# A change to a kernel

A Trainium2 kernel in raw Bass. Each change is traced through the code before it is run; then its result is given, and at the end why.

## The inputs

From the reference program:

~~~python
kernel_name = 'mk_flamingo_gated_d1_seqx_r4_9af99c'
~~~

The reference program's inputs, by name, type and shape:

~~~text
x: float32 [8, 256, 256]
ctx_1024: float32 [8, 120, 256]
g_xattn: float32 [1]
g_ffn: float32 [1]
L0_xattn_W: float32 [256, 256]
L0_xattn_b: float32 [256]
L0_ffn_expert_sel: float32 [64, 256]
L0_ffn_keys: float32 [64, 256, 128]
L0_ffn_values: float32 [64, 128, 256]
~~~

## The kernel

This version passes the check below. Parts that the changes do not touch are left out, as marked.

~~~python
from contextlib import ExitStack
import concourse.bass as bass
from concourse import mybir
from concourse.bass import ds
F32 = mybir.dt.float32
BF16 = mybir.dt.bfloat16
I32 = mybir.dt.int32
U32 = mybir.dt.uint32
ALU = mybir.AluOpType
ACT = mybir.ActivationFunctionType
AX = mybir.AxisListType
P = 128
EPS = 1e-5
TABLES = "natural_log_exp_and_others"
class At:
    def __init__(self, offset, register=None, step=0):
        self.offset, self.register, self.step = offset, register, step
    def __add__(self, n):
        return At(self.offset + n, self.register, self.step)
    def __sub__(self, n):
        return self + -n
    @property
    def value(self):
        return self.offset if self.register is None else self.register * self.step + self.offset
    def div(self, n):
        return At(self.offset // n, self.register, self.step // n)
    def mod(self, n):
        return self.offset % n
def after(engine, semaphore, count, each=1):
    if not isinstance(count, At):
        count = At(count)
    if count.register is None and count.offset <= 0:
        return
    engine.wait_ge(semaphore, count.value * each)
def flamingo_block(nc, x, ctx, g_xattn, g_ffn, w_q, b_q, expert_sel, keys, values, out):
    B, S, D = x.shape
    M = ctx.shape[1]
    E = expert_sel.shape[0]
    F = keys.shape[2]
    K = 4
    N = B * S
    C = D // P
    T = N // P
    TB = S // P
    MS = M + E
    OS = D + E
    W = D + 1
    Q = 4
    H = P // Q
    PITCH = P + N
    NOWHERE = float(1 << 20)
    FR = 2
    FE = 16
# ... lines 54 to 69 stand in the diff
    ADDED = (1, 3, 6, 8, 10, 12, 14)
    LATE = 24
# ... lines 72 to 78 stand in the diff
    out_tiles = out.rearrange("b (p s) d -> p b s d", p=P)
    x_slots = nc.dram_tensor("x_slots", [E * PITCH, W], F32).ap()
    slot_blocks = x_slots.rearrange("(e b r) w -> e b (r w)", e=E, r=FR)
    y_rows = nc.dram_tensor("y_rows", [N * K, D], F32).ap()
    y_tiles = y_rows.rearrange("(t p k) d -> p t (k d)", p=P, k=K)
    with ExitStack() as stack:
        def sb(name, shape, dt=F32):
            return stack.enter_context(nc.sbuf_tensor(name, shape, dt))
        def sem(name):
            return stack.enter_context(nc.semaphore(name))
        bank = stack.enter_context(nc.psum_tensor("bank", [P, 8, 512], F32))
        keys_sb = sb("keys_sb", [P, E * C, F])
        values_sb = sb("values_sb", [P, E, D])
# ... lines 92 to 94 left out
        late_values = values_sb[:].rearrange("p e d -> p (e d)")[:, (E - LATE) * D:]
# ... lines 96 to 105 left out
        hidT = shared[:, 0:2 * RING * P].rearrange("p (u n) -> p u n", u=2 * RING)
        routing = sb("routing", [P, Q * C * F])
        keys_now = [shared[:, 2 * RING * P:2 * RING * P + Q * C * F].rearrange("p (a f) -> p a f", a=Q),
                    routing[:].rearrange("p (a f) -> p a f", a=Q)]
        values_now = sb("values_now", [P, 2, Q, D])
# ... lines 111 to 114 left out
        result_at = by_place[:, 0:TILES + REST * V].bitcast(U32)
# ... lines 116 to 122 left out
        gate_neg = sb("gate_neg", [P, 1])
        ident = sb("ident", [P, P])
        eps_col = sb("eps_col", [P, 1])
        ones_bf = sb("ones_bf", [P, P], BF16)
# ... lines 127 to 137 stand in the diff
        ln1 = sb("ln1", [P, T])
        rstd1 = sb("rstd1", [P, T])
        xT = sb("xT", [P, 2 * RING, D])
        top_dot = sb("top_dot", [P, T])
# ... lines 142 to 153 left out
        quad_out = chosen[:].rearrange("p t k e -> p (t k e)").bitcast(F32).rearrange("p (n f) -> p n f", f=F)
        picked = routing[:, 0:2 * K * E].rearrange("p (t k e) -> p t k e", t=2, k=K)
        own_dot, logit, odds, score = (
            routing[:, (K + n) * 2 * E:(K + n + 1) * 2 * E].rearrange("p (t e) -> p t e", t=2) for n in range(4))
# ... lines 158 to 172 stand in the diff
        rest_rows = sb("rest_rows", [1, SPARE - Q * QUADS], I32)
# ... lines 174 to 179 stand in the diff
        diag = values_sb[:].rearrange("p e d -> p (e d)")[:, 0:len(ADDED) * K * P].rearrange(
            "p (t k n) -> p t k n", t=len(ADDED), k=K)
        pX, pPT, pO, rank_ps = bank[:, 0, 0:D], bank[0:M, 5, 0:P], bank[:, 6, 0:OS], bank[:, 4, 0:E]
# ... lines 183 to 185 left out
        pSel, pBq = bank[:, 1, 256:256 + C * E], bank[:, 1, 0:C]
        def pT(i): return bank[:, i, :]
        def pH(i): return bank[:, (3, 6, 7)[i], 0:2 * P]
# ... lines 189 to 196 stand in the diff
        ident_ok, ident_zero, ones_ok, consts_ok, g_exp, g_own, tanh_ok = (
            sem(n) for n in ("ident_ok", "ident_zero", "ones_ok", "consts_ok", "g_exp", "g_own", "tanh_ok"))
        sel_own, sel_ok, sel_T, selT_ok, bq_T, wsum_ok, bq_ok = (
            sem(n) for n in ("sel_own", "sel_ok", "sel_T", "selT_ok", "bq_T", "wsum_ok", "bq_ok"))
        c_T, c_Tc, c_M, c_Mc, c_B, c_Bc, c_S, c_Sc = (
            sem(f"c_{n}") for n in ("T", "Tc", "M", "Mc", "B", "Bc", "S", "Sc"))
        a_stats, a_var, a_ln, a_std, a_rstd, a_st, a_stc = (
            sem(f"a_{n}") for n in ("stats", "var", "ln", "std", "rstd", "st", "stc"))
        a_T, a_Tc, a_S, a_dot, a_max, a_exp, a_PT, a_PTc, a_inv, a_O, a_x2 = (
            sem(f"a_{n}") for n in ("T", "Tc", "S", "dot", "max", "exp", "PT", "PTc", "inv", "O", "x2"))
        b_own, b_u, b_stats, b_var, b_ln, b_rstd, b_odds, b_score, b_top, b_at, b_hot = (
            sem(f"b_{n}") for n in ("own", "u", "stats", "var", "ln", "rstd", "odds", "score", "top", "at", "hot"))
# ... lines 209 to 226 stand in the diff
            return 0 <= t < T
        own_tiles = [t for t in range(T) if t not in ADDED]
        ALONE_LAST = 3
# ... lines 230 to 234 left out
        def unit_of_batch(b):
            return next(n for n, (first, last) in enumerate(units) if first <= b < last)
        def group_of_tile(t):
            return next(n for n, (first, last) in enumerate(groups) if first <= t < last)
# ... lines 239 to 267 stand in the diff
                used_i[0:1, 1:2], engines=[eng.engine], min_val=0, max_val=REST * V,
                skip_runtime_bounds_check_because="it follows from a sum over experts of ceil((count - P) / H)")[1][0]
        def block_experts(eng, quad, quads):
            experts = nc.values_load_multi_w_load_instructions(
                expert_of[0:1, ds((quad.value) * Q, Q * quads)], engines=[eng.engine], min_val=0, max_val=E - 1,
                skip_runtime_bounds_check_because="they are sums over one expert's number at most")[1]
            return [experts[Q * n:Q * n + Q] for n in range(quads)]
# ... lines 275 to 281 left out
        def _(sp):
# ... lines 283 to 303 left out
            def late_keys_in(first, last):
                sp.dma_start(keys_sb[:, first * C:last * C, :], k_src[:, first * C:last * C, :]).then_inc(late_in, 16)
            def late_values_in(first, last):
                sp.dma_start(values_sb[:, first:last, :], v_src[:, first:last, :]).then_inc(late_in, 16)
            sp.wait_ge(padding_ok, 2)
            for e in range(0, E, FE):
                sp.dma_start(slot_blocks[e:e + FE, 0:P // FR, :].rearrange("e b w -> b e w"),
                             padding[P // 4:P - P // 4].rearrange("b (e w) -> b e w", e=1).broadcast_to([P // FR, FE, FR * W])
                             ).then_inc(padded, 16)
            def rows_at(table, count):
                return nc.values_load_multi_w_load_instructions(
                    table, engines=[sp.engine], min_val=0, max_val=E * PITCH - P,
                    skip_runtime_bounds_check_because="they are slots of the expert or the padding in front")[1]
            def buffer_free(p):
# ... lines 318 to 338 stand in the diff
                        load_last(t, at_rows[e])
                        e += 1
                    else:
                        load_blocks(t, at_rows[q:q + Q])
                        q += Q
            late_keys_in(FREE_KEYS, E)
# ... lines 345 to 358 stand in the diff
                turn_alone(first)
            sp.wait_ge(r_first, 2)
            sp.wait_ge(r_table, 1)
# ... lines 362 to 364 left out
            def turn(p, quad):
                at_rows = rows_at(rest_rows[0:1, ds(((quad - QUADS).value) * Q, Q * V)], Q * V)
# ... lines 367 to 379 left out
            for t in range(T):
                after(sp, yg_in[t % 4], t // 4, 16)
                sp.dma_start(yg[:, t, :], y_tiles[:, t, :]).then_inc(yg_in[t % 4], 16)
            sp.wait_ge(out_done, 16 * (B + 1))
        @block.gpsimd
        def _(pool):
            pool.memset(ident[:], 0.0).then_inc(ident_zero, 1)
            pool.wait_ge(ident_zero, 1)
            pool.affine_select(out=ident[:], in_=ident[:], compare_op=ALU.not_equal, fill=1.0, base=0,
                               pattern=[[-1, P]], channel_multiplier=1).then_inc(ident_ok, 1)
            pool.memset(eps_col[:], EPS).then_inc(consts_ok, 1)
            pool.memset(ones_bf[:], 1.0).then_inc(ones_ok, 1)
# ... lines 392 to 398 stand in the diff
            pool.affine_select(out=before[:], in_=ones_bf[:], compare_op=ALU.is_gt, fill=0.0, base=0,
                               pattern=[[1, P]], channel_multiplier=-1).then_inc(consts_ok, 1)
            pool.affine_select(out=from_[:], in_=ones_bf[:], compare_op=ALU.is_ge, fill=0.0, base=0,
                               pattern=[[-1, P]], channel_multiplier=1).then_inc(consts_ok, 1)
            iota(result_row[:].rearrange("p (t k) -> p t k", k=K), [[P * K, T], [1, K]],
                 channel_multiplier=K).then_inc(consts_ok, 1)
# ... lines 405 to 412 stand in the diff
                pool.wait_ge(p_rows, 2 * (t + 1))
                pool.wait_ge(p_pos, t + 1)
                for k in range(K):
                    pool.indirect_dma_start(
                        x_slots, bass.IndirectOffsetOnAxis(ap=pos_i[:, t * K + k:t * K + k + 1].bitcast(U32), axis=0),
                        rows[:, t % RB * K + k, :], None,
# ... lines 419 to 426 stand in the diff
            for p in range(TILES // 2):
                scatter_results(p)
            used = rest_used(pool)
# ... lines 430 to 433 left out
        def _(pe):
            def context_T(n):
# ... lines 436 to 438 left out
                for c in range(C):
                    for b in range(2):
                        mm = pe.transpose(ctx_ps[:, c * PAIR + b * M:c * PAIR + (b + 1) * M],
# ... lines 442 to 579 left out
            for s in range(FIRST, T + 3):
# ... lines 581 to 595 left out
                if s in STAT_T:
                    stat_T(STAT_T[s])
                if s in CONTEXT_T:
# ... lines 599 to 633 stand in the diff
                after(pe, e_keys, quad + 1, Q)
                for c in range(C):
                    for a in range(Q):
                        at = c * P + a * H
                        mm = pe.matmul(pQ(ring)[a * H:(a + 1) * H, :], xgT[:, 2 * ring + u, at:at + H],
                                       keys_now[quad.mod(2)][:, a, c * F:(c + 1) * F], start=c == 0, stop=c == C - 1,
# ... lines 640 to 646 stand in the diff
                                 start=True, stop=True)
            def result_quad(u, ring, bank_of, quad):
                after(pe, e_values, quad + 1, Q)
                for a in range(Q):
                    mm = pe.matmul(pY(bank_of)[a * H:(a + 1) * H, u * D:(u + 1) * D],
# ... lines 652 to 697 stand in the diff
                after(pe, e_Tc, p + 1, 2)
                for u in range(V):
                    mm = hidden_quad(u, 0, quad + u)
                mm.then_inc(e_H, 2)
                after(pe, e_h, p + 1, 2)
                for u in range(V):
                    mm = result_quad(u, 0, 0, quad + u)
                mm.then_inc(e_Y, 2)
            rest_turns(pe, turn, used)
            pe.transpose(bank[0:M, 0, 0:P], ident[:, 0:M], ident[:]).then_inc(experts_done, 1)
# ... lines 708 to 717 left out
        def _(act):
# ... lines 719 to 839 left out
            for s in range(FIRST, T + 3):
# ... lines 841 to 857 left out
                if s - 1 in CONTEXT_T:
                    context_T(CONTEXT_T[s - 1])
                if s in STAT_T:
# ... lines 861 to 897 stand in the diff
            def turn(p, quad):
                rows_out(p, 0)
                results_out(p, 0)
            rest_turns(act, turn, used)
            for b in range(B):
                for t in range(TB * b, TB * (b + 1)):
                    if t in ADDED:
                        act.wait_ge(y_sum, ADDED.index(t) + 1)
                        act.copy(xs[:, t, :], pSum(ADDED.index(t) % 2)).then_inc(y_added, 1)
# ... lines 907 to 915 left out
        def _(dve):
# ... lines 917 to 1040 left out
            for s in range(FIRST, T + 3):
# ... lines 1042 to 1044 left out
                    row(s - 2)
                if live(s - 3):
                    picks(s - 3)
                if live(s - 2):
# ... lines 1049 to 1054 stand in the diff
                    best_at(s - 2)
                    choose(s - 2)
                if live(s - 1):
                    behind_attention(s - 1)
# ... lines 1059 to 1061 left out
            def own(*instructions):
                for ins in instructions:
                    ins.then_inc(r_own, 1)
                counted[0] += len(instructions)
                dve.wait_ge(r_own, counted[0])
            dve.wait_ge(r_count, 1)
            dve.tensor_scalar(alone_rows[:], rank_ps[0:1, 0:ALONE], float(-P), None, ALU.add).then_inc(r_first, 1)
            dve.tensor_scalar(mixed_rows[:, :, 0:GE], rank_ps[0:1, ALONE:E].rearrange("p (n u) -> p n u", u=GE),
# ... lines 1070 to 1146 stand in the diff
                experts = block_experts(dve, quad, V)
                keep_places(p)
                for u in range(V):
# ... lines 1150 to 1155 left out
            dve.tensor_scalar(gate, gate, gate_neg[:, 0:1], None, ALU.mult).then_inc(gates_ok, 1)
            dve.wait_ge(gates_ok, 1)
# ... lines 1158 to 1191 left out
~~~

## The check

Each version is built for the chip and then run in the instruction-level simulator with its race detector on. The run must end, and the outputs must be finite and agree with the reference within bounds. A version can fail by a data race, a semaphore race, a deadlock, NaN or inf, wrong values, a read of memory that it has not written, or a refusal by the build. The simulator fills memory that was never written with NaN and refuses most reads of bytes that still belong to an earlier tile.

## Change 1, to the kernel above

~~~diff
--- before.py
+++ after.py
@@ -54,16 +54,19 @@
     RB = 5
     R = 10
     ALONE = 40
-    MIXED = "eeqeeqeeeqeeqeeqe" * 2
+    EARLY = 6
+    EARLY_T = 12
+    MIXED = "eeeeqeeeeeqeee" * 2
     GROUPS = 2
-    TILES = ALONE + len(MIXED)
-    QUADS = MIXED.count("q")
+    TILES = EARLY + ALONE + len(MIXED)
+    QUADS = EARLY + MIXED.count("q")
     GE, GQ = (MIXED.count(kind) // GROUPS for kind in "eq")
     V = 2
-    REST = 25
+    REST = 30
     RING = 3
     PAIRS = R // 2
     UNITS = N * K // H - Q * Q
+    PLACES = UNITS + Q * EARLY
     SPARE = Q * (QUADS + REST * V)
     PAIR = 2 * M
     PT = 2 * TB
@@ -72,7 +75,7 @@
     FREE_KEYS, FREE_VALUES = 56, (50, 61)
     LATE_LOADS = 5
     assert (D, M <= P, F, C, TB, E, N * K) == (2 * P, True, P, 2, 2, 64, 8192)
-    assert R == PAIRS * V and TILES % 2 == 0 and REST % PAIRS == 0 and Q * (QUADS + REST * V) >= UNITS
+    assert R == PAIRS * V and TILES % 2 == 0 and REST % PAIRS == 0 and SPARE >= PLACES and EARLY % 2 == 0
     assert ALONE + MIXED.count("e") == E and E - LATE >= ALONE and ALONE % R == 0 and MIXED[:2] == "ee"
     assert MIXED == MIXED[:len(MIXED) // GROUPS] * GROUPS
     x_batches = x.rearrange("b (p s) d -> p b (s d)", p=P)
@@ -127,11 +130,12 @@
         before = sb("before", [P, P], BF16)
         upto = sb("upto", [P, P], BF16)
         from_ = sb("from_", [P, P], BF16)
-        iota_f = sb("iota_f", [P, UNITS])
+        iota_f = sb("iota_f", [P, PLACES])
         region_bf = sb("region_bf", [1, 2, E], BF16)
         over_col = sb("over_col", [E, 1])
+        early_at = sb("early_at", [E, 1])
         expert_col = sb("expert_col", [E, 1])
-        block_off = sb("block_off", [1, UNITS])
+        block_off = sb("block_off", [1, PLACES])
         result_row = sb("result_row", [P, T * K])
         stats1 = sb("stats1", [P, T, 6])
         mv1 = sb("mv1", [P, T, 2])
@@ -158,15 +162,21 @@
         pos_i = sb("pos_i", [P, T * K], I32)
         on_diag = sb("on_diag", [E, E])
         end_at = sb("end_at", [E, 1])
-        count_i = sb("count_i", [E, 2], I32)
-        units_f = sb("units_f", [E, 1])
-        units_bf = sb("units_bf", [E, 1], BF16)
+        count_i = sb("count_i", [E, 4], I32)
+        units_f = sb("units_f", [E, 2])
+        early_f = sb("early_f", [E, 1])
+        units_bf = sb("units_bf", [E, 2], BF16)
         unit_end = sb("unit_end", [E, 1])
         unit_start = sb("unit_start", [E, 1])
+        late_base = sb("late_base", [E, 1])
+        late_end = sb("late_end", [E, 1])
+        late_start = sb("late_start", [E, 1])
         lead = sb("lead", [E, 1])
-        done = sb("done", [E, UNITS])
-        unit_of = sb("unit_of", [E, UNITS])
-        row_f = sb("row_f", [1, UNITS])
+        lead_from = sb("lead_from", [E, 1])
+        done, unit_of = (routing[0:E, n * PLACES:(n + 1) * PLACES] for n in range(2))
+        row_f = sb("row_f", [1, PLACES])
+        early_rows = sb("early_rows", [1, Q * EARLY], I32)
+        early_experts = sb("early_experts", [1, Q * EARLY], I32)
         alone_rows = sb("alone_rows", [1, ALONE], I32)
         mixed_rows = sb("mixed_rows", [1, GROUPS, GE + Q * GQ], I32)
         expert_of = sb("expert_of", [1, SPARE], I32)
@@ -174,6 +184,8 @@
         used_i = sb("used_i", [1, 2], I32)
         turns_i = sb("turns_i", [1, 1], I32)
         xg = rows[:, 0:R, :]
+        keys_early = late_values[:, 0:2 * Q * C * F].rearrange("p (n a f) -> p n a f", n=2, a=Q)
+        assert 2 * Q * C * F <= (FREE_VALUES[0] - E + LATE) * D
         y_sb = rows[:, R:2 * R, 0:D]
         xgT = xT
         yg = keys_sb[:].rearrange("p (t a) f -> p t (a f)", t=T)
@@ -189,8 +201,8 @@
         def pY(i): return bank[:, 4 + i, :]
         def pQ(i): return bank[:, (6, 7, 3)[i], 2 * P:2 * P + F]
         def pSum(i): return bank[:, 6 + i, 0:D]
-        end_ps, total_ps = bank[0:E, 5, 2 * UNITS:2 * UNITS + 1], bank[0:1, 5, 2 * UNITS + 4:2 * UNITS + 5]
-        lead_ps, expert_ps = (bank[0:1, 5, n * UNITS:(n + 1) * UNITS] for n in (0, 1))
+        end_ps, total_ps = bank[0:E, 5, PLACES:PLACES + 2], bank[0:E, 5, PLACES + 4:PLACES + 6]
+        lead_ps, expert_ps = bank[0:1, 5, 0:PLACES], bank[0:1, 4, E:E + PLACES]
         ctx_in = [sem(f"ctx_in{i}") for i in range(B // 2)]
         x_in = [sem(f"x_in{i}") for i in range(B)]
         wq_in, bq_in, sel_in, g_in, weights_in = (sem(f"{n}_in") for n in ("wq", "bq", "sel", "g", "weights"))
@@ -209,18 +221,19 @@
         p_R, p_picked, p_pos, p_row, p_rows = (sem(f"p_{n}") for n in ("R", "picked", "pos", "row", "rows"))
         scattered = [sem(f"scattered{i}") for i in range(RB)]
         padding_ok, padded, late_in = sem("padding_ok"), sem("padded"), sem("late_in")
-        r_count, r_own, r_first, r_units, r_end, r_unit, r_block, r_table, gates_ok = (
-            sem(n) for n in ("r_count", "r_own", "r_first", "r_units", "r_end", "r_unit", "r_block", "r_table",
-                             "gates_ok"))
+        r_count, r_own, r_first, r_units, r_end, r_unit, r_block, r_early, r_table, gates_ok = (
+            sem(n) for n in ("r_count", "r_own", "r_first", "r_units", "r_end", "r_unit", "r_block", "r_early",
+                             "r_table", "gates_ok"))
+        r_landed = sem("r_landed")
         e_Q, e_Qc = sem("e_Q"), sem("e_Qc")
-        xg_in, first_in = [sem(f"xg_in{i}") for i in range(PAIRS)], sem("first_in")
+        xg_in = [sem(f"xg_in{i}") for i in range(PAIRS)]
         e_T, e_Tc, e_H, e_h, e_Y, e_y, e_at, e_keys, e_values = (
             sem(f"e_{n}") for n in ("T", "Tc", "H", "h", "Y", "y", "at", "keys", "values"))
         y_out = [sem(f"y_out{i}") for i in range(PAIRS)]
         yg_in = [sem(f"yg_in{i}") for i in range(4)]
         experts_done, diag_ok, y_sum, y_added, y_mixed, out_done = (
             sem(n) for n in ("experts_done", "diag_ok", "y_sum", "y_added", "y_mixed", "out_done"))
-        CONSTS = 11
+        CONSTS = 12
         TABLE = 4
         block = stack.enter_context(nc.Block())
         def live(t):
@@ -239,29 +252,36 @@
         FIRST = 5
         CONTEXT_T, CONTEXT_M, CONTEXT_BS, STAT_T = {8: 3}, {5: 3, 9: 4}, {6: 3, 10: 4}, {6: 3, 10: 4}
         def kind_of(t):
-            return "e" if t < ALONE else MIXED[t - ALONE] if t < TILES else "q"
+            if t < EARLY or t >= TILES:
+                return "q"
+            return "e" if t < EARLY + ALONE else MIXED[t - EARLY - ALONE]
         def expert_at(t):
             return sum(kind_of(s) == "e" for s in range(t))
         def quad_at(t):
             return sum(kind_of(s) == "q" for s in range(t))
         quad_tiles = [t for t in range(TILES) if kind_of(t) == "q"]
-        assert all(t // 2 < u // 2 for t, u in zip(quad_tiles, quad_tiles[1:]))
+        assert all(t // 2 < u // 2 for t, u in zip(quad_tiles[EARLY - 1:], quad_tiles[EARLY:]))
+        EARLY_PAIRS = EARLY // 2
+        def place_in(t):
+            return (t + Q) % R
         def slots_in(p):
             def landed(pair):
-                return sum(16 if kind_of(t) == "e" else 16 * Q for t in (2 * pair, 2 * pair + 1) if t)
+                return sum(16 if kind_of(t) == "e" else 16 * Q for t in (2 * pair, 2 * pair + 1))
             return At(sum(landed(n) for n in range(p.mod(PAIRS), p.offset + 1, PAIRS)), p.register, 2 * 16 * Q)
         def rows_by(p):
-            return min(p + 2 + (p > 1), TILES // 2)
+            return min(p + 2 + (p > EARLY_PAIRS + 1), TILES // 2)
         def hidden_by(p):
-            return min(p + 1 + (p > 2), TILES // 2)
-        def parts_of(p):
-            return [slice(0, 1), slice(1, 2)] if p == 0 else [slice(0, 2)]
-        def place_of(part, ring, last=RING - 1):
-            return last if part.start else ring
+            return min(p + 1 + (p > EARLY_PAIRS + 2), TILES // 2)
         def begun(by, p):
-            return range(by(p - 1) if p or by is rows_by else 0, by(p))
+            return range(by(p - 1) if p > EARLY_PAIRS or by is rows_by else EARLY_PAIRS, by(p))
         def quads_of(p):
             return [(u, 2 * p + u) for u in range(2) if kind_of(2 * p + u) == "q"]
+        def early_block_experts(eng):
+            eng.wait_ge(r_early, 2)
+            experts = nc.values_load_multi_w_load_instructions(
+                early_experts[0:1, 0:Q * EARLY], engines=[eng.engine], min_val=0, max_val=E - 1,
+                skip_runtime_bounds_check_because="they are sums over one expert's number at most")[1]
+            return [experts[Q * n:Q * n + Q] for n in range(EARLY)]
         def rest_used(eng):
             eng.wait_ge(r_table, TABLE)
             return nc.values_load_multi_w_load_instructions(
@@ -318,21 +338,22 @@
                 after(sp, e_T, p - PAIRS + 1, 2)
                 after(sp, e_at, p - PAIRS + 1, 2)
             def load_last(t, first):
-                sp.dma_start(xg[:, t % R, :], x_slots[ds(first, P), :]).then_inc(xg_in[t % R // 2] if t else first_in, 16)
+                sp.dma_start(xg[:, place_in(t), :], x_slots[ds(first, P), :]).then_inc(xg_in[t % R // 2], 16)
             def load_blocks(t, firsts):
                 for a, first in enumerate(firsts):
-                    sp.dma_start(xg[a * H:(a + 1) * H, t % R, :], x_slots[ds(first, H), :]).then_inc(xg_in[t % R // 2], 16)
+                    sp.dma_start(xg[a * H:(a + 1) * H, place_in(t), :], x_slots[ds(first, H), :]).then_inc(xg_in[t % R // 2], 16)
             def turn_alone(first, at_rows=None):
                 at_rows = at_rows or rows_at(alone_rows[0:1, first:first + R], R)
                 for u in range(R):
-                    if u % 2 == 0:
-                        buffer_free(At((first + u) // 2))
-                    load_last(first + u, at_rows[u])
+                    t = EARLY + first + u
+                    if t % 2 == 0:
+                        buffer_free(At(t // 2))
+                    load_last(t, at_rows[u])
             def group_mixed(n):
                 at_rows = rows_at(mixed_rows[0:1, n, :], GE + Q * GQ)
                 e, q = 0, GE
                 each = len(MIXED) // GROUPS
-                for t in range(ALONE + n * each, ALONE + (n + 1) * each):
+                for t in range(EARLY + ALONE + n * each, EARLY + ALONE + (n + 1) * each):
                     if t % 2 == 0:
                         buffer_free(At(t // 2))
                     if kind_of(t) == "e":
@@ -345,14 +366,21 @@
             late_values_in(*FREE_VALUES)
             sp.wait_ge(a_S, T)
             late_keys_in(E - LATE, FREE_KEYS)
+            sp.wait_ge(padded, 16 * E // FE)
+            sp.wait_ge(r_early, 1)
+            blocks = rows_at(early_rows[0:1, 0:Q * EARLY], Q * EARLY)
+            for n in range(RB):
+                sp.wait_ge(scattered[n], 16 * K * len(range(n, EARLY_T + 1, RB)))
+            for t in range(EARLY):
+                load_blocks(t, blocks[Q * t:Q * t + Q])
             sp.wait_ge(a_O, T)
-            sp.wait_ge(padded, 16 * E // FE)
             sp.wait_ge(r_first, 1)
             first_rows = rows_at(alone_rows[0:1, 0:2 * R], 2 * R)
             for n in range(RB):
                 sp.wait_ge(scattered[n], 16 * K * len(range(n, T, RB)))
             for first in range(0, 2 * R, R):
                 turn_alone(first, first_rows[first:first + R])
+            sp.wait_ge(e_H, 2 * 2)
             late_values_in(E - LATE, FREE_VALUES[0])
             late_values_in(FREE_VALUES[1], E)
             for first in range(2 * R, ALONE, R):
@@ -392,7 +420,7 @@
             def iota(out, pattern, base=0, channel_multiplier=0):
                 return pool.iota(out, pattern=pattern, base=base, channel_multiplier=channel_multiplier,
                                  allow_small_or_imprecise_dtypes=True)
-            iota(iota_f[:], [[1, UNITS]]).then_inc(consts_ok, 1)
+            iota(iota_f[:], [[1, PLACES]]).then_inc(consts_ok, 1)
             iota(region_bf[:, 0, :], [[N, E]]).then_inc(consts_ok, 1)
             iota(region_bf[:, 1, :], [[P, E]], base=P).then_inc(consts_ok, 1)
             pool.wait_ge(ones_ok, 1)
@@ -405,8 +433,9 @@
             pool.affine_select(out=upto[:], in_=ones_bf[:], compare_op=ALU.is_ge, fill=0.0, base=0,
                                pattern=[[1, P]], channel_multiplier=-1).then_inc(consts_ok, 1)
             iota(over_col[:], [[0, 1]], base=P + P - (H - 1), channel_multiplier=PITCH).then_inc(consts_ok, 1)
+            iota(early_at[:], [[0, 1]], base=P + P - (H - 1), channel_multiplier=PITCH).then_inc(consts_ok, 1)
             iota(expert_col[:], [[0, 1]], channel_multiplier=1).then_inc(consts_ok, 1)
-            iota(block_off[:], [[-H, UNITS]], base=-P - H).then_inc(consts_ok, 1)
+            iota(block_off[:], [[-H, PLACES]], base=-P - H).then_inc(consts_ok, 1)
             last_slot = pool.to_reg(E * PITCH - 1)
             last_result = pool.to_reg(N * K - 1)
             for t in range(T):
@@ -419,8 +448,8 @@
                         bounds_check=last_slot, oob_is_err=False).then_inc(scattered[t % RB], 16)
             def scatter_results(p):
                 for t in (2 * p, 2 * p + 1):
-                    if p == 0 or t % 2 == 0:
-                        pool.wait_ge(e_y, t + 1 if p == 0 else 2 * (p + 1))
+                    if t % 2 == 0:
+                        pool.wait_ge(e_y, 2 * (p + 1))
                     pool.indirect_dma_start(
                         y_rows, bass.IndirectOffsetOnAxis(ap=result_at[:, t:t + 1], axis=0), y_sb[:, t % R, :], None,
                         bounds_check=last_result, oob_is_err=False).then_inc(y_out[p % PAIRS], 16)
@@ -599,35 +628,35 @@
                     context_T(CONTEXT_T[s])
             pe.wait_ge(p_picked, T)
             choices(T - 1, from_).then_inc(r_count, 1)
-            pe.wait_ge(r_units, 1)
+            pe.wait_ge(r_units, 2)
             pe.matmul(end_ps, upto[0:E, 0:E], units_bf[:], start=True, stop=True).then_inc(r_end, 1)
-            pe.matmul(total_ps, ones_bf[0:E, 0:1], units_bf[:], start=True, stop=True).then_inc(r_end, 1)
-            pe.wait_ge(r_unit, 1)
-            pe.matmul(lead_ps, lead[:], unit_of[:], start=True, stop=True).then_inc(r_block, 1)
-            pe.matmul(expert_ps, expert_col[:], unit_of[:], start=True, stop=True).then_inc(r_block, 1)
+            pe.matmul(total_ps, ones_bf[0:E, 0:E], units_bf[:], start=True, stop=True).then_inc(r_end, 1)
+            for n in range(2):
+                pe.wait_ge(r_unit, 2 * n + 2)
+                pe.matmul(lead_ps, lead[:], unit_of, start=n == 0, stop=False, skip_group_check=True).then_inc(r_block, 1)
+                pe.matmul(expert_ps, expert_col[:], unit_of, start=n == 0, stop=False,
+                          skip_group_check=True).then_inc(r_block, 1)
             pe.wait_ge(weights_in, 16 * 2 * (E - LATE) // 8)
-            def slots_T(p, ring, part=slice(0, 2)):
-                if part.start == 0 and part.stop == 1:
-                    pe.wait_ge(first_in, 16)
-                else:
-                    after(pe, xg_in[p.mod(PAIRS)], slots_in(p))
-                for u in range(part.start, part.stop):
+            def slots_T(p, ring):
+                after(pe, xg_in[p.mod(PAIRS)], slots_in(p))
+                for u in range(2):
                     for c in range(C):
-                        mm = pe.transpose(pT(place_of(part, ring))[:, u * D + c * P:u * D + (c + 1) * P],
-                                          xg[:, 2 * p.mod(PAIRS) + u, c * P:(c + 1) * P], ident[:])
-                mm.then_inc(e_T, part.stop - part.start)
-            def hidden(u, ring, expert, place):
+                        mm = pe.transpose(pT(ring)[:, u * D + c * P:u * D + (c + 1) * P],
+                                          xg[:, place_in(2 * p.mod(PAIRS) + u), c * P:(c + 1) * P], ident[:])
+                mm.then_inc(e_T, 2)
+            def hidden(u, ring, expert):
                 for c in range(C):
-                    mm = pe.matmul(pH(place)[:, u * P:(u + 1) * P], keys_sb[:, expert * C + c, :],
+                    mm = pe.matmul(pH(ring)[:, u * P:(u + 1) * P], keys_sb[:, expert * C + c, :],
                                    xgT[:, 2 * ring + u, c * P:(c + 1) * P], start=c == 0, stop=c == C - 1)
                 return mm
-            def hidden_quad(u, ring, quad):
+            def hidden_quad(u, ring, quad, keys_of=None):
                 after(pe, e_keys, quad + 1, Q)
+                keys_of = keys_now[quad.mod(2)] if keys_of is None else keys_of
                 for a in range(Q):
                     for c in range(C):
                         at = c * P + a * H
                         mm = pe.matmul(pH(ring)[:, u * P + a * H:u * P + (a + 1) * H],
-                                       keys_now[quad.mod(2)][:, a, c * F:(c + 1) * F],
+                                       keys_of[:, a, c * F:(c + 1) * F],
                                        xgT[:, 2 * ring + u, at:at + H], start=c == 0, stop=c == C - 1)
                 return mm
             def quad_rows(u, ring, quad):
@@ -640,7 +669,7 @@
                                        tile_position=(0, a * H))
                 mm.then_inc(e_Q, 1)
             def quad_turned(u, ring, quad):
-                after(pe, e_Qc, quad + 1)
+                after(pe, e_Qc, quad - EARLY + 1)
                 return pe.transpose(pH(ring)[:, u * P:(u + 1) * P], quad_out[:, quad.mod(2), :], ident[:])
             def result(u, ring, bank_of, expert):
                 return pe.matmul(pY(bank_of)[:, u * D:(u + 1) * D], hidT[:, 2 * ring + u, :], values_sb[:, expert, :],
@@ -652,46 +681,61 @@
                                    hidT[:, 2 * ring + u, a * H:(a + 1) * H], values_now[:, quad.mod(2), a, :],
                                    start=True, stop=True, tile_position=(0, a * H))
                 return mm
+            def early_hidden(p):
+                pe.wait_ge(e_Tc, 2 * p + 2)
+                for u in range(2):
+                    quad = 2 * p + u
+                    mm = hidden_quad(u, p, At(quad), keys_early[:, quad - 2, :, :] if quad in (2, 3) else None)
+                mm.then_inc(e_H, 2)
+            def early_results(p):
+                pe.wait_ge(e_h, 2 * p + 2)
+                after(pe, e_y, 2 * (p - 1))
+                for u in range(2):
+                    mm = result_quad(u, p, p % 2, At(2 * p + u))
+                mm.then_inc(e_Y, 2)
             pe.wait_ge(c_Mc, len(units))
             pe.wait_ge(r_table, TABLE)
-            pe.wait_ge(scattered[(T - 1) % RB], 16 * K * len(range((T - 1) % RB, T, RB)))
-            for n in range(4):
-                pe.matmul(bank[:, 7, 0:D], ident[:], values_sb[:, 0, :], start=True, stop=True)
-            def hidden_rows(n, part):
-                if n == ALONE // 2:
+            slots_T(At(0), 0)
+            slots_T(At(1), 1)
+            early_hidden(0)
+            slots_T(At(2), 2)
+            early_hidden(1)
+            early_results(0)
+            early_hidden(2)
+            early_results(1)
+            early_results(2)
+            def hidden_rows(n):
+                if n == (EARLY + ALONE) // 2:
                     pe.wait_ge(late_in, 16 * LATE_LOADS)
-                pe.wait_ge(e_Tc, 2 * n + part.stop)
+                pe.wait_ge(e_Tc, 2 * n + 2)
                 for u, t in quads_of(n):
                     quad_rows(u, n % RING, At(quad_at(t)))
-                for u in range(part.start, part.stop):
+                for u in range(2):
                     t = 2 * n + u
                     if kind_of(t) == "e":
-                        mm = hidden(u, n % RING, expert_at(t), place_of(part, n % RING))
+                        mm = hidden(u, n % RING, expert_at(t))
                 if not quads_of(n):
-                    mm.then_inc(e_H, part.stop - part.start)
+                    mm.then_inc(e_H, 2)
             def quads_turned(n):
                 for u, t in quads_of(n):
                     quad_turned(u, n % RING, At(quad_at(t))).then_inc(e_H, 2)
-            def results(p, part):
-                pe.wait_ge(e_h, 2 * p + part.stop)
-                after(pe, e_y, 2 * (p - 1) if p > 1 else 2 * p)
-                for u in range(part.start, part.stop):
+            def results(p):
+                pe.wait_ge(e_h, 2 * p + 2)
+                after(pe, e_y, 2 * (p - 1))
+                for u in range(2):
                     t = 2 * p + u
-                    mm = (result(u, p % RING, place_of(part, p % 2, 1), expert_at(t)) if kind_of(t) == "e" else
+                    mm = (result(u, p % RING, p % 2, expert_at(t)) if kind_of(t) == "e" else
                           result_quad(u, p % RING, p % 2, At(quad_at(t))))
-                mm.then_inc(e_Y, part.stop - part.start)
-            for part in parts_of(0):
-                slots_T(At(0), 0, part)
-            for p in range(TILES // 2):
+                mm.then_inc(e_Y, 2)
+            slots_T(At(EARLY_PAIRS), 0)
+            for p in range(EARLY_PAIRS, TILES // 2):
                 for n in begun(hidden_by, p):
-                    for part in parts_of(n):
-                        hidden_rows(n, part)
+                    hidden_rows(n)
                 for n in begun(rows_by, p):
                     slots_T(At(n), n % RING)
                 for n in begun(hidden_by, p):
                     quads_turned(n)
-                for part in parts_of(p):
-                    results(p, part)
+                results(p)
             used = rest_used(pe)
             def turn(p, quad):
                 slots_T(p, 0)
@@ -861,37 +905,49 @@
                     deviation(STAT_T[s])
                 if live(s - 1):
                     deviation_behind(s - 1)
-            def rows_out(p, ring, part=slice(0, 2)):
-                if part.stop == 1:
-                    act.wait_ge(e_T, 1)
-                else:
-                    after(act, e_T, p + 1, 2)
-                act.copy(xgT[:, 2 * ring + part.start:2 * ring + part.stop, :].rearrange("p u d -> p (u d)"),
-                         pT(place_of(part, ring))[:, part.start * D:part.stop * D]).then_inc(e_Tc, part.stop - part.start)
+            def rows_out(p, ring):
+                after(act, e_T, p + 1, 2)
+                act.copy(xgT[:, 2 * ring:2 * ring + 2, :].rearrange("p u d -> p (u d)"), pT(ring)).then_inc(e_Tc, 2)
             def quad_rows_out(quad, ring):
-                after(act, e_Q, quad + 1)
+                after(act, e_Q, quad - EARLY + 1)
                 act.copy(quad_out[:, quad.mod(2), :], pQ(ring)).then_inc(e_Qc, 1)
-            def results_out(p, bank_of, part=slice(0, 2)):
-                if part.stop == 1:
-                    act.wait_ge(e_Y, 1)
-                else:
-                    after(act, e_Y, p + 1, 2)
+            def results_out(p, bank_of):
+                after(act, e_Y, p + 1, 2)
                 after(act, y_out[p.mod(PAIRS)], p.div(PAIRS), 2 * 16)
                 n = 2 * p.mod(PAIRS)
-                act.copy(y_sb[:, n + part.start:n + part.stop, :],
-                         pY(place_of(part, bank_of, 1))[:, part.start * D:part.stop * D].rearrange("p (u d) -> p u d", d=D)
-                         ).then_inc(e_y, part.stop - part.start)
-            for part in parts_of(0):
-                rows_out(At(0), 0, part)
-            for p in range(TILES // 2):
+                act.copy(y_sb[:, n:n + 2, :], pY(bank_of).rearrange("p (u d) -> p u d", d=D)).then_inc(e_y, 2)
+            def early_values(quad):
+                for a, expert in enumerate(early_experts_of[quad]):
+                    act.copy(values_now[:, quad % 2, a, :],
+                             values_sb[:, ds(expert, 1), :].rearrange("p a n -> p (a n)")).then_inc(e_values, 1)
+            def rows_landed(t):
+                act.wait_ge(scattered[t % RB], 16 * K * len(range(t % RB, t + 1, RB)))
+            early_experts_of = early_block_experts(act)
+            act.wait_ge(weights_in, 16 * 2 * (E - LATE) // 8)
+            early_values(0)
+            early_values(1)
+            rows_out(At(0), 0)
+            rows_out(At(1), 1)
+            rows_out(At(2), 2)
+            rows_landed(EARLY_T)
+            results_out(At(0), 0)
+            early_values(2)
+            early_values(3)
+            rows_landed(EARLY_T + 1)
+            results_out(At(1), 1)
+            early_values(4)
+            early_values(5)
+            results_out(At(2), 0)
+            rows_landed(EARLY_T + 2)
+            rows_out(At(EARLY_PAIRS), 0)
+            for p in range(EARLY_PAIRS, TILES // 2):
                 for n in begun(hidden_by, p):
                     for u, t in quads_of(n):
                         quad_rows_out(At(quad_at(t)), n % RING)
                 rows_of = list(begun(rows_by, p))
                 for n in rows_of[:1]:
                     rows_out(At(n), n % RING)
-                for part in parts_of(p):
-                    results_out(At(p), p % 2, part)
+                results_out(At(p), p % 2)
                 for n in rows_of[1:]:
                     rows_out(At(n), n % RING)
             used = rest_used(act)
@@ -1049,6 +1105,11 @@
                     best(s - 2)
                 if live(s - 3):
                     places(s - 3)
+                if s - 3 == EARLY_T:
+                    dve.scalar_tensor_tensor(out=on_diag[:], in0=rank_ps[0:E, :], scalar=float(P - (H - 1)),
+                                             in1=ident[0:E, 0:E], op0=ALU.add, op1=ALU.mult).then_inc(r_landed, 1)
+                    dve.wait_ge(r_landed, 1)
+                    dve.tensor_reduce(early_at[0:ALONE], on_diag[0:ALONE, :], AX.X, ALU.add).then_inc(r_landed, 1)
                 if live(s):
                     highest(s)
                 if live(s - 2):
@@ -1070,77 +1131,101 @@
                               float(-P), None, ALU.add).then_inc(r_first, 1)
             own(dve.tensor_tensor(on_diag[:], rank_ps[0:E, :], ident[0:E, 0:E], ALU.mult))
             own(dve.tensor_reduce(end_at[:], on_diag[:], AX.X, ALU.add))
-            own(dve.tensor_scalar(count_i[:, 0:1], end_at[:], over_col[:, 0:1], 0.0, ALU.subtract, ALU.max))
-            own(dve.tensor_scalar(count_i[:, 1:2], count_i[:, 0:1], H.bit_length() - 1, None, ALU.logical_shift_right))
-            dve.tensor_copy(units_bf[:], count_i[:, 1:2]).then_inc(r_units, 1)
-            own(dve.tensor_copy(units_f[:], count_i[:, 1:2]),
+            dve.wait_ge(r_landed, 2)
+            own(dve.tensor_scalar(count_i[:, 0:1], end_at[:], over_col[:, 0:1], 0.0, ALU.subtract, ALU.max),
+                dve.tensor_scalar(count_i[:, 1:2], end_at[:], early_at[:, 0:1], 0.0, ALU.subtract, ALU.max))
+            own(dve.tensor_scalar(count_i[:, 2:4], count_i[:, 0:2], H.bit_length() - 1, None, ALU.logical_shift_right))
+            own(dve.tensor_copy(units_f[:], count_i[:, 2:4]))
+            own(dve.tensor_tensor(early_f[:], units_f[:, 0:1], units_f[:, 1:2], ALU.subtract))
+            dve.tensor_copy(units_bf[:, 0:1], early_f[:]).then_inc(r_units, 1)
+            dve.tensor_copy(units_bf[:, 1:2], units_f[:, 1:2]).then_inc(r_units, 1)
+            dve.wait_ge(r_end, 2)
+            own(dve.tensor_copy(unit_end[:], end_ps[:, 0:1]),
+                dve.tensor_tensor(unit_start[:], end_ps[:, 0:1], early_f[:], ALU.subtract))
+            own(dve.tensor_scalar(done, iota_f[0:E, :], unit_end[:, 0:1], None, ALU.is_ge),
+                dve.tensor_tensor(lead_from[:], unit_start[:], units_f[:, 1:2], ALU.subtract))
+            dve.scalar_tensor_tensor(out=lead[:], in0=lead_from[:], scalar=float(H), in1=end_at[:],
+                                     op0=ALU.mult, op1=ALU.add).then_inc(r_unit, 1)
+            dve.scalar_tensor_tensor(out=unit_of, in0=iota_f[0:E, :], scalar=unit_start[:, 0:1], in1=done,
+                                     op0=ALU.is_ge, op1=ALU.subtract).then_inc(r_unit, 1)
+            own(dve.tensor_scalar(late_base[:], total_ps[:, 0:1], float(Q * EARLY), None, ALU.max),
                 dve.memset(expert_of[:], 0), dve.memset(rest_rows[:], 0))
-            dve.wait_ge(r_end, 2)
-            own(dve.tensor_copy(unit_end[:], end_ps),
-                dve.tensor_tensor(unit_start[:], end_ps, units_f[:], ALU.subtract),
-                dve.tensor_scalar(turns_i[:, 0:1], total_ps, float(Q - 1), None, ALU.add))
-            own(dve.tensor_scalar(done[:], iota_f[0:E, :], unit_end[:, 0:1], None, ALU.is_ge),
-                dve.scalar_tensor_tensor(out=lead[:], in0=unit_start[:], scalar=float(H), in1=end_at[:],
-                                         op0=ALU.mult, op1=ALU.add))
-            dve.scalar_tensor_tensor(out=unit_of[:], in0=iota_f[0:E, :], scalar=unit_start[:, 0:1], in1=done[:],
+            own(dve.tensor_tensor(late_end[:], end_ps[:, 1:2], late_base[:], ALU.add),
+                dve.scalar_tensor_tensor(out=turns_i[:, 0:1], in0=total_ps[0:1, 1:2], scalar=float(Q - 1),
+                                         in1=late_base[0:1, :], op0=ALU.add, op1=ALU.add))
+            own(dve.tensor_tensor(late_start[:], late_end[:], units_f[:, 1:2], ALU.subtract))
+            dve.wait_ge(r_block, 2)
+            own(dve.tensor_tensor(row_f[:, 0:Q * EARLY], lead_ps[:, 0:Q * EARLY], block_off[:, 0:Q * EARLY], ALU.add))
+            dve.tensor_scalar(early_rows[:], row_f[:, 0:Q * EARLY], 0.0, None, ALU.max).then_inc(r_early, 1)
+            dve.tensor_copy(early_experts[:], expert_ps[:, 0:Q * EARLY]).then_inc(r_early, 1)
+            own(dve.tensor_scalar(done, iota_f[0:E, :], late_end[:, 0:1], None, ALU.is_ge))
+            dve.scalar_tensor_tensor(out=lead[:], in0=late_start[:], scalar=float(H), in1=end_at[:],
+                                     op0=ALU.mult, op1=ALU.add).then_inc(r_unit, 1)
+            dve.scalar_tensor_tensor(out=unit_of, in0=iota_f[0:E, :], scalar=late_start[:, 0:1], in1=done,
                                      op0=ALU.is_ge, op1=ALU.subtract).then_inc(r_unit, 1)
-            dve.wait_ge(r_block, 2)
+            dve.wait_ge(r_block, 4)
             own(dve.tensor_tensor(row_f[:], lead_ps, block_off[:], ALU.add))
-            dve.tensor_scalar(mixed_rows[:, :, GE:], row_f[:, 0:Q * QUADS].rearrange("p (n a) -> p n a", a=Q * GQ), 0.0,
+            dve.tensor_scalar(mixed_rows[:, :, GE:],
+                              row_f[:, Q * EARLY:Q * QUADS].rearrange("p (n a) -> p n a", a=Q * GQ), 0.0,
                               None, ALU.max).then_inc(r_table, 1)
-            dve.tensor_scalar(rest_rows[:, 0:UNITS - Q * QUADS], row_f[:, Q * QUADS:UNITS], 0.0, None,
+            dve.tensor_scalar(rest_rows[:, 0:PLACES - Q * QUADS], row_f[:, Q * QUADS:PLACES], 0.0, None,
                               ALU.max).then_inc(r_table, 1)
-            dve.tensor_copy(expert_of[:, 0:UNITS], expert_ps).then_inc(r_table, 1)
+            dve.tensor_copy(expert_of[:, 0:PLACES], expert_ps).then_inc(r_table, 1)
             own(dve.tensor_scalar(used_i[:, 0:1], turns_i[:, 0:1], Q.bit_length() - 1, None, ALU.logical_shift_right))
             dve.tensor_scalar(used_i[:, 1:2], used_i[:, 0:1], float(-QUADS), 0.0, ALU.add, ALU.max).then_inc(r_table, 1)
             own(dve.reciprocal(gate, top[:, :, 0:K]),
                 dve.tensor_scalar(gate_neg[:], gate_tanh[:, 1:2], -1.0, None, ALU.mult))
-            def relu(p, ring, part=slice(0, 2)):
-                if part.stop == 1:
-                    dve.wait_ge(e_H, 1)
-                else:
-                    after(dve, e_H, p + 1, 2)
-                dve.tensor_scalar(hidT[:, 2 * ring + part.start:2 * ring + part.stop, :].rearrange("p u n -> p (u n)"),
-                                  pH(place_of(part, ring))[:, part.start * P:part.stop * P], 0.0, None,
-                                  ALU.max).then_inc(e_h, part.stop - part.start)
-            def keep_places(p, part=slice(0, 2)):
-                if part.stop == 1:
-                    dve.wait_ge(first_in, 16)
-                else:
-                    after(dve, xg_in[p.mod(PAIRS)], slots_in(p))
-                n, each = 2 * p.mod(PAIRS) + part.start, part.stop - part.start
-                dve.tensor_copy(result_at[:, ds(p.value * 2 + part.start, each)].rearrange("p (u a) -> p u a", a=1),
-                                xg[:, n:n + each, D:W]).then_inc(e_at, each)
-            def keys_out(quad, experts):
+            def relu(p, ring):
+                after(dve, e_H, p + 1, 2)
+                dve.tensor_scalar(hidT[:, 2 * ring:2 * ring + 2, :].rearrange("p u n -> p (u n)"),
+                                  pH(ring), 0.0, None, ALU.max).then_inc(e_h, 2)
+            def keep_places(p):
+                after(dve, xg_in[p.mod(PAIRS)], slots_in(p))
+                n = place_in(2 * p.mod(PAIRS))
+                dve.tensor_copy(result_at[:, ds(p.value * 2, 2)].rearrange("p (u a) -> p u a", a=1),
+                                xg[:, n:n + 2, D:W]).then_inc(e_at, 2)
+            def keys_out(quad, experts, keys_of=None):
+                keys_of = keys_now[quad.mod(2)] if keys_of is None else keys_of
                 for a, expert in enumerate(experts):
-                    dve.tensor_copy(keys_now[quad.mod(2)][:, a, :],
+                    dve.tensor_copy(keys_of[:, a, :],
                                     keys_sb[:, ds(expert * C, C), :].rearrange("p c f -> p (c f)")).then_inc(e_keys, 1)
             def values_out(quad, experts):
                 for a, expert in enumerate(experts):
                     dve.tensor_copy(values_now[:, quad.mod(2), a, :],
                                     values_sb[:, ds(expert, 1), :].rearrange("p a n -> p (a n)")).then_inc(e_values, 1)
-            experts = []
-            for p in range(TILES // 2):
+            experts = early_block_experts(dve)
+            dve.wait_ge(weights_in, 16 * 2 * (E - LATE) // 8)
+            dve.wait_ge(a_O, T)
+            keys_out(At(0), experts[0])
+            keys_out(At(1), experts[1])
+            keys_out(At(2), experts[2], keys_early[:, 0, :, :])
+            keys_out(At(3), experts[3], keys_early[:, 1, :, :])
+            keep_places(At(0))
+            relu(At(0), 0)
+            keys_out(At(4), experts[4])
+            keys_out(At(5), experts[5])
+            keep_places(At(1))
+            relu(At(1), 1)
+            keep_places(At(2))
+            relu(At(2), 2)
+            for p in range(EARLY_PAIRS, TILES // 2):
                 for n in range(GROUPS):
-                    if p == quad_tiles[n * GQ] // 2 - 4:
+                    if p == quad_tiles[EARLY + n * GQ] // 2 - 4:
                         if n == 0:
-                            dve.wait_ge(weights_in, 16 * 2 * (E - LATE) // 8)
                             dve.wait_ge(late_in, 16 * LATE_LOADS)
                             dve.wait_ge(r_table, TABLE)
-                        experts += block_experts(dve, At(n * GQ), GQ)
+                        experts += block_experts(dve, At(EARLY + n * GQ), GQ)
                 for n in begun(hidden_by, p):
-                    for part in parts_of(n):
-                        if n == 0:
-                            keep_places(At(0), part)
-                        relu(At(n), n % RING, part)
+                    if n == EARLY_PAIRS:
+                        keep_places(At(n))
+                    relu(At(n), n % RING)
                 for n in begun(rows_by, p):
                     keep_places(At(n))
                 for quad, t in enumerate(quad_tiles):
-                    if t // 2 == p + 4:
+                    if quad >= EARLY and t // 2 == p + 4:
                         keys_out(At(quad), experts[quad])
-                    if t // 2 == p + 2:
-                        if quad >= 2:
-                            dve.wait_ge(e_Y, quad_tiles[quad - 2] // 2 * 2 + 2)
+                    if quad >= EARLY and t // 2 == p + 2:
+                        dve.wait_ge(e_Y, quad_tiles[quad - 2] // 2 * 2 + 2)
                         values_out(At(quad), experts[quad])
             used = rest_used(dve)
             def turn(p, quad):
~~~

### Trace

1. The hunks in order.
- Constants: EARLY=6, EARLY_T=12, a new MIXED, PLACES, REST=30.
- Tables: iota_f, block_off and row_f widen to PLACES. early_at, early_f, late_* and lead_from are new. done and unit_of become slices of `routing`. early_rows and early_experts are new.
- keys_early lies over late_values.
- PSUM: end_ps and total_ps become two columns in bank 5, lead_ps stays in bank 5, expert_ps goes to bank 4.
- Semaphores: r_early and r_landed are added, first_in is dropped, CONSTS becomes 12.
- Helpers: place_in, slots_in, rows_by and hidden_by shift by three pairs.
- SP: early block loads, and a wait on e_H. Pool: one iota, a simpler scatter wait.
- PE: two lead/expert passes and an early pipeline. ACT: early_values and rows_landed.
- DVE: early_at at s=15, the two-pass table, early keys.

2. Sizes. MIXED is 14 letters twice with two "q" each, so GE=12, GQ=2, QUADS=10, TILES=6+40+28=74. UNITS=8192/32-16=240 and PLACES=264. SPARE=4*(10+60)=280, which holds 264. rest_rows has 240 columns, all set by the memset, and the table write fills 224 of them. done and unit_of need 528 of the 1024 columns of `routing`. Bank 5 uses 0:264, 264:266 and 268:270; bank 4 uses 64:328. All fit. result_at needs 134 columns of by_place, whose size is in left-out lines.

3. Are the early blocks really landed? early_at is the rank diagonal plus P-(H-1), taken after places(12). Late units are ceil((end-P-landed)/32), and early block j has its top at end-P-32*(units_late+j), at or below landed. With early total under 24, empty places give 0 plus a negative block_off, clipped to row 0, which is padding. With more than 24, late_base takes the total, so the two passes use disjoint places. The arithmetic holds.

4. early_at reads rank_ps. `dve.wait_ge(r_landed, 1)` completes that read before DVE reaches choose(13). Whether PE may add tile 12's `from_` part once picks(12) has signalled stands in left-out lines 442-579. The printed lines do not decide it. Partitions from ALONE on keep the iota value, so their early count is zero, and early experts stay below 40.

5. Row buffers. T=16, RB=5, K=4. Early tiles 0..5 sit at place_in 4..9, the slots of tiles 11 and 12. SP waits for `range(n, EARLY_T + 1, RB)`, that is 3,3,3,2,2 tiles, so those slots are free. y_sb places 0,1 are rows 10,11 (tile 12), places 2..5 are rows 12..15 (tile 13), and 6..9 are tile 14. ACT calls rows_landed(12), (13) and (14) in exactly those positions. Tile 15's slots 0..3 receive tiles 6..9, after SP's wait for all scatters. This closes.

6. xg_in. Early pairs add 8*16=128 each, which is what landed() gives. Pair 5 reuses xg_in[0], and buffer_free waits for e_T 2 and e_at 2. Closed.

7. Early keys and values. Quads 0,1 use keys_now; 2,3 use keys_early; 4,5 reuse keys_now after relu(0), which waits e_H 2. keys_early is values_sb experts 40..47, reloaded only after `sp.wait_ge(e_H, 2 * 2)`, the end of hidden pair 1. ACT writes values 2,3 after results_out(0) (e_Y 2), and 4,5 after results_out(1). DVE's values_out(6) waits e_Y 6, by which time PE has met e_values 24. No counter is mixed.

8. Deadlock walk. PE runs slots 0,1, hidden 0, slots 2, hidden 1 (e_Tc 4, e_keys 16, both before relu(0) on DVE), results 0, hidden 2 (e_keys 24 after relu(0)), results 1 (e_values 16 after results_out(0)), results 2. Each wait has an earlier producer. Main loop: p=3 begins hidden 3 and slots 4; p=5 begins slots 6,7; p=6 hidden 6,7. results(3) writes bank 5 after e_y 4. PE's late_in wait comes at n=23, while SP issues the last late load after tile 25. No cycle.

9. Two-pass accumulation. Pass 0 has start=True in bank 5 (lead) and in bank 4 (expert); pass 1 has start=False, and no other start comes between on PE. The has_written bits therefore survive and the sums are right. lead and unit_of are rewritten only after `dve.wait_ge(r_block, 2)`.

10. Does anyone touch bank 5 while pass 0 writes it? DVE signals
`op0=ALU.is_ge, op1=ALU.subtract).then_inc(r_unit, 1)`, bringing r_unit to 2. PE's `pe.wait_ge(r_unit, 2 * n + 2)` then passes at n=0, and PE issues `pe.matmul(lead_ps, lead[:], unit_of, ...)`, writing partition 0, columns 0:264 of bank 5. DVE's next instruction is `dve.tensor_scalar(late_base[:], total_ps[:, 0:1], ...)`, reading bank 5, partitions 0:64, column 268. Then come late_end from end_ps (column 265) and turns_i from total_ps[0:1]. DVE's first wait on PE is `dve.wait_ge(r_block, 2)`, after all three reads.

11. Is there some other order? PE does not wait on r_own or on anything that follows late_base. DVE's r_end wait covers only the earlier matmuls. So three reads in bank 5, quadrant 0 run unordered against a TensorE write in the same bank and quadrant. The columns differ, but the Trainium skill's PSUM page says disjoint columns still collide there, raising PSUM_COLLISION with wrong data for the reader. Before the change, every end_ps and total_ps read was inside an `own` that completed before r_unit was raised. The removed lines also put half of pair 0 in another bank through place_of, so that PE wrote one bank while another engine read the other.

12. Pass 1 for the same fault: PE waits r_unit 4, raised after the early row_f and early_experts reads in DVE order, and the next reads follow r_block 4. Clean. Early pipeline banks: pT 0,1,2; pH 3,6,7; pY 4,5,4, with early_results(2) waiting e_y 2. Clean.

13. Weighing. Arithmetic, buffers and counters hold. The unordered bank 5 access in step 10 exists on every schedule, since no semaphore separates it. It concerns disjoint bytes, so it shows only if banks are checked, which the check's terms for races may include. Step 4 is a lesser doubt. The forecast is a race by PSUM bank conflict between the pass 0 lead matmul and the late_base group of reads.

Verdict before the run: it fails with a data race (chance of passing: 36 in 100).

### Result

The version failed with a data race.

~~~text
PsumBankConflict: PSUM bank conflict (core 0): PE WRITE(bank) and the earlier DVE READ(bank) both use PSUM bank 5, partitions 0-31, and nothing orders them: the earlier instruction is DVE instruction #275 and engine PE is only synchronized with DVE instructions through #274.
Prior Instruction I-4993 : DVE TensorScalarPtr out=[dt.float32@late_base_set:[[1, 64], [1, 1]]] in=[dt.float32@bank_set+2828:[[4096, 64], [1, 1]], 24] op0=AluOpType.max reverse0=False op1=AluOpType.bypass reverse1=False apply_transpose=False is_tensor_scalar_addr=False is_scalar_tensor_tensor=False is_tensor_tensor_scan=False negate_second_output=False  update:S[r_own]++1
Current Instruction I-2466 :  PE Matmult wait:S[r_unit]>=2 out=[dt.float32@bank_set+2560:[[4096, 1], [1, 264]]] in=[dt.float32@routing_set+264:[[1024, 64], [1, 264]], dt.float32@lead_set:[[1, 64], [1, 1]]] start_tensor_calc=True stop_tensor_calc=False tile_size=(64, 32) tile_position=(0, 0)  update:S[r_block]++1
~~~

## Trying a fix

Step 10 found this fault. bank_set+2828 is column 268 of bank 5, the late_base read (DVE #275); bank_set+2560 is I-2466, the pass 0 lead matmul behind r_unit>=2. Reading for late_base, late_end and turns_i before r_unit rises orders all three.

~~~diff
--- before.py
+++ after.py
@@ -1145,8 +1145,4 @@
             own(dve.tensor_scalar(done, iota_f[0:E, :], unit_end[:, 0:1], None, ALU.is_ge),
                 dve.tensor_tensor(lead_from[:], unit_start[:], units_f[:, 1:2], ALU.subtract))
-            dve.scalar_tensor_tensor(out=lead[:], in0=lead_from[:], scalar=float(H), in1=end_at[:],
-                                     op0=ALU.mult, op1=ALU.add).then_inc(r_unit, 1)
-            dve.scalar_tensor_tensor(out=unit_of, in0=iota_f[0:E, :], scalar=unit_start[:, 0:1], in1=done,
-                                     op0=ALU.is_ge, op1=ALU.subtract).then_inc(r_unit, 1)
             own(dve.tensor_scalar(late_base[:], total_ps[:, 0:1], float(Q * EARLY), None, ALU.max),
                 dve.memset(expert_of[:], 0), dve.memset(rest_rows[:], 0))
@@ -1154,4 +1150,8 @@
                 dve.scalar_tensor_tensor(out=turns_i[:, 0:1], in0=total_ps[0:1, 1:2], scalar=float(Q - 1),
                                          in1=late_base[0:1, :], op0=ALU.add, op1=ALU.add))
+            dve.scalar_tensor_tensor(out=lead[:], in0=lead_from[:], scalar=float(H), in1=end_at[:],
+                                     op0=ALU.mult, op1=ALU.add).then_inc(r_unit, 1)
+            dve.scalar_tensor_tensor(out=unit_of, in0=iota_f[0:E, :], scalar=unit_start[:, 0:1], in1=done,
+                                     op0=ALU.is_ge, op1=ALU.subtract).then_inc(r_unit, 1)
             own(dve.tensor_tensor(late_start[:], late_end[:], units_f[:, 1:2], ALU.subtract))
             dve.wait_ge(r_block, 2)
~~~

Both `own` groups finish before either r_unit increment, so every end_ps and total_ps read precedes the pass 0 matmuls. Their inputs need only r_end 2, which DVE has already awaited, so no cycle arises and no count changes. The risk lies in later faults that the first one hid: the early pipeline overlays keys_early and routing on buffers whose earlier users stand partly in left-out lines. That keeps the chance moderate. Chance of passing: 62 in 100.

The patched version passed the check.

The pass bears out the order given in the forecast, and no fault hidden behind the first one showed; the patched version was not run on a chip. The patch cures the fault and keeps the change whole. It gives up the overlap of the three reads with the pass 0 matmuls, and it also puts the `expert_of` and `rest_rows` memsets, which read no PSUM, ahead of those matmuls.

## Why change 1 failed

Rule, from the Trainium skill's PSUM page: two engines may not use one PSUM bank and 32-partition quadrant unordered, even at disjoint columns. In the kernel before the change, every read of `end_ps` and `total_ps` stood in an `own` ahead of the r_unit increment, so PE's wait for r_unit covered them all. On a chip an overlap in time raises PSUM_COLLISION and can corrupt `late_base`; whether the two overlap there was not run.

The trace in hindsight. Steps 10 and 11 decided it, and both hold: the first finds the pair, the second says what ordered the reads before.

One clause of step 8 is false, without effect on the forecast: it puts e_Tc 4 "before relu(0) on DVE", but e_Tc is raised by ACT, in `rows_out(At(1), 1)`, and relu(0) needs only e_H 2, so nothing puts e_Tc 4 before it. That wait still has its producer, so the deadlock walk stands. Step 1 says that the four helpers shift by three pairs. That holds for the thresholds of `rows_by` and `hidden_by` only: `place_in` shifts the buffer by four places, and `slots_in` only stops leaving out tile 0. Steps 5 and 6 use the right forms.

Step 4 left one doubt, whether PE may touch `rank_ps` while `early_at` is being taken, because lines 442-579 are left out. The patch leaves those lines as they were, and the patched version passes, so the simulator raises no objection; a chip is not settled by that. Step 2's size of by_place also rested on left-out lines, and the pass shows that it fits. Step 13's reserve, that the fault shows only if banks are checked, is settled by the message.

To carry over. When a change splits a computation into passes and reads PSUM values again after the semaphore that releases the next matmul, list every later read by bank and quadrant, not by column, and check that each one that shares both with the matmul's output is ordered against it, either because the matmul waits for the read or because the read waits for the matmul.
